# A change to a kernel

A Trainium2 kernel in raw Bass. Each change is traced through the code before it is run; then its result is given, and at the end why.

## The inputs

From the reference program:

~~~python
kernel_name = 'mk_conv_preact_d4_conv_nchw32_r2_b2d618'
~~~

The reference program's inputs, by name, type and shape:

~~~text
x: float32 [4, 32, 256, 256]
L0_conv_weight: float32 [32, 32, 3, 3]
L0_conv_bias: float32 [32]
L1_conv_weights1: float32 [32, 32, 32, 32]
L1_conv_weights2: float32 [32, 32, 32, 32]
L2_conv_conv_w: float32 [32, 32]
L2_conv_conv_b: float32 [32]
L3_conv_conv_w: float32 [1152, 201]
L3_conv_bn_gamma: float32 [1152]
L3_conv_bn_beta: float32 [1152]
L3_conv_bn_mean: float32 [1152]
L3_conv_bn_var: float32 [1152]
~~~

## The kernel

This version passes the check below. Parts that the changes do not touch are left out, as marked.

~~~python
from contextlib import ExitStack
import concourse.bass as bass
from concourse import mybir
ALU = mybir.AluOpType
ACT = mybir.ActivationFunctionType
AX = mybir.AxisListType
F32 = mybir.dt.float32
BF16 = mybir.dt.bfloat16
F32R = mybir.dt.float32r
ds = bass.ds
B, C, H, W = 4, 32, 256, 256
P = 128
HO, WO = H // 2, W // 2
PW = WO + 2
IMG_N = (HO + 2) * PW
MODES = 32
RT = 4
NT = HO // RT
TILE = RT * WO
NPOOL = 5
KW = 52
TAPS3 = 9
FEAT = C * 3
EPS = 1e-5
NCH, CR = 8, 16
CN = CR * WO
L1PE = NT + 8 + 2
NPAIR = NT // 2
RP = 2 * RT
STRIP = (RP + 2) * PW
ARENA = 24064
LINKS = 152
WR_DONE = (1, 0, 4, 6, 2, 3, 5, 7)
WR_DVE = (1, 4, 6)
MIX_ROWS = 20
MAXV = 127.0
MAGIC = 12582912.0
MAX_ROWS = [(0, 0), (0, 2), (2, 0), (2, 2), (1, 0), (1, 2), (0, 1), (2, 1), (1, 1)]
CST = {}
# ... lines 40 to 44 left out
CST_N = _n
def shifts(radius, m, n):
    found = [(d, 2 * d + m - n + radius) for d in (-1, 0, 1)]
    found = [(d, k) for d, k in found if 0 <= k <= 2 * radius]
    return found[0][0], found[0][1], len(found)
def pool_windows(parity):
    return [(i * H // NPOOL - parity + 1) // 2 for i in range(NPOOL)]
def build(nc, x, w0, b0, w2, b2, mixw, w3a, w3b, bn, cst, out):
    with ExitStack() as ctx:
        def sb(name, n, dt=F32):
            return ctx.enter_context(nc.sbuf_tensor(name, [P, n], dt))
        def sem(name):
            return ctx.enter_context(nc.semaphore(name))
# ... lines 58 to 60 left out
        img = sb("img", IMG_N)
        consts = sb("consts", CST_N)
        w0q = sb("w0q", 288, BF16)
        taps0 = sb("taps0", 9 * P, BF16)
        w2r = sb("w2r", P)
        w3h = [sb(f"w3h{k}", 9 * P, F32R) for k in range(2)]
        w3l = [sb(f"w3l{k}", 9 * P, F32R) for k in range(2)]
        bnst = sb("bnst", NT * 6)
        small = sb("small", 160)
        psum = ctx.enter_context(nc.psum_tensor("psum", [P, 8, 512], F32))
        SMALL_BANK = 6
        gn_dram = nc.dram_tensor("gn_dram", (P, IMG_N), F32, kind="Internal").ap()
        mx_dram = nc.dram_tensor("mx_dram", (TAPS3, HO * WO), F32, kind="Internal").ap()
        grid = img[:, :].rearrange("p (r w) -> p r w", w=PW)
        def rows(r, n, c=1, w=WO):
            return grid[:, ds(r, n), c:c + w]
        def tile4(ap):
            return ap.rearrange("p (r w) -> p r w", w=WO)
        def cs(name, p0=0, p1=P):
            return consts[p0:p1, CST[name][0]:CST[name][1]]
        def wk(off, n, p0=0, p1=P):
            return work[p0:p1, off:off + n]
        used = [0]
        def col(n=1):
            used[0] += n
            assert used[0] <= 160
            return small[:, used[0] - n:used[0]]
# ... lines 88 to 95 left out
        zero = sb("zero", 64)
        def wkr(off, n):
            return workr[:, off:off + n]
        xa = [wk(4096 * k, 4096) for k in range(2)]
        junk = [wk(8192 + 2048 * k, 2048).bitcast(BF16) for k in range(2)]
        bnrow = [wk(1152 * k, 1152) for k in range(8)]
        zrow = wk(9216, 1152)
        w3_raw = [wk(12288 + 1152 * k, 1152) for k in range(2)]
        w0f = wk(14592, 288)
        q16 = work[:, 0:IMG_N // 2].bitcast(BF16)
        qgrid = q16.rearrange("p (r w) -> p r w", w=PW)
        ybuf = [wk(8450 + 2048 * k, 2048) for k in range(2)]
# ... lines 108 to 132 left out
        s2_t = wk(11700, 2 * 8 * PW)
        f1_t = wk(13784, 2 * TILE)
        f2_t = wk(14808, 2 * TILE)
        feath = [[wkr(15832 + TILE * (4 * k + f), TILE) for f in range(2)] for k in range(2)]
        featl = [[wkr(15832 + TILE * (4 * k + 2 + f), TILE) for f in range(2)] for k in range(2)]
        pd_t = [wk(19928 + 512 * k, 512) for k in range(6)]
        acc_t = [wk(23000 + 512 * k, 512) for k in range(2)]
        mxt = wk(19928, 512)
        mz = wk(20440, 512)
        s_const, s_fill = sem("s_const"), sem("s_fill")
        s_xa = [sem(f"s_xa{k}") for k in range(2)]
        s_minmax, s_sums = sem("s_minmax"), sem("s_sums")
        s_mom0, s_mom0ps, s_var0, s_root0 = sem("s_mom0"), sem("s_mom0ps"), sem("s_var0"), sem("s_root0")
        s_amax, s_amaxps, s_adiag, s_adps = sem("s_amax"), sem("s_amaxps"), sem("s_adiag"), sem("s_adps")
        s_bnrow, s_bnvar, s_bnroot, s_w3, s_biasrow = (sem("s_bnrow"), sem("s_bnvar"), sem("s_bnroot"),
                                                       sem("s_w3"), sem("s_biasrow"))
# ... lines 149 to 162 left out
        s_gn3, s_gnd = sem("s_gn3"), sem("s_gnd")
        s_mxp, s_mxr, s_mxz, s_mxd = sem("s_mxp"), sem("s_mxr"), sem("s_mxz"), sem("s_mxd")
        s_striph, s_stripl, s_ones = sem("s_striph"), sem("s_stripl"), sem("s_ones")
        s_inr = [sem(f"s_inr{k}") for k in range(2)]
        s_ins, s_inm, s_half, s_fmax, s_hi, s_lo, s_two = (sem("s_ins"), sem("s_inm"), sem("s_half"), sem("s_fmax"),
                                                           sem("s_hi"), sem("s_lo"), sem("s_two"))
        s_y3, s_pd, s_acc = sem("s_y3"), sem("s_pd"), sem("s_acc")
        s_out = [sem(f"s_out{k}") for k in range(2)]
        s_held, s_res, s_ident = sem("s_held"), sem("s_res"), sem("s_ident")
        def hold(eng, s, value):
            eng.wait_ge(s, value)
            eng.sem_inc(s_held, 1)
        V, A, G, T = nc.vector, nc.scalar, nc.gpsimd, nc.tensor
        sbk = psum[:, SMALL_BANK, :]
        class Chain:
            def __init__(self, eng, s, base):
                self.eng, self.s, self.base, self.n = eng, s, base, 0
            def __call__(self, ins):
                self.n += 1
                ins.then_inc(self.s, 1)
                self.eng.wait_ge(self.s, self.base + self.n)
        block = ctx.enter_context(nc.Block())
        @block.sync
        def _(sp):
            for dst, src in ((consts[:, :], cst), (w0f, w0), (b0c, b0), (w2r[:, :], w2), (b2c, b2),
                             (w3_raw[0][0:FEAT + TAPS3, :], w3a), (w3_raw[1][0:FEAT, :], w3b)):
                sp.dma_start(dst, src).then_inc(s_const, 16)
            chunks = x.rearrange("b p (i n) -> p b i n", n=4096)
            sp.sem_inc(s_minmax, 2)
# ... lines 192 to 201 left out
            sp.wait_ge(s_zero, 1)
            sp.dma_start(mx_dram.rearrange("a n -> (a n)").rearrange("(p n) -> p n", p=P), zrow).then_inc(s_mx0, 16)
            sp.wait_ge(s_w3, 1)
            sp.dma_start(w3_raw[0][105:106, :], bnrow[5][96:97, :]).then_inc(s_biasrow, 16)
            sp.wait_ge(s_biasrow, 16)
            sp.wait_ge(s_mx0, 16)
            with sp.Fori(0, B) as b:
                for e in range(NCH):
                    sp.wait_ge(s_res, b * NT + (4 * e + 4))
                    sp.dma_start(rows(1 + CR * e, CR),
                                 x[b, :, CN * e:CN * (e + 1)].rearrange("p (r w) -> p r w", w=WO)
                                 ).then_inc(s_x[e], 16)
                for k in range(2):
                    hold(sp, s_out[k], b * (8 * NT) + 1)
                for k in range(8):
                    if k == 2:
                        hold(sp, s_l1pe, b * L1PE + (NT + 8))
                    if k == 4:
# ... lines 220 to 226 left out
                    for d in range(2):
                        sp.dma_start(mixed2[64 * s:64 * s + 64, 512 * d:512 * d + 512],
                                     mixed[64 * d:64 * d + 64, :]).then_inc(s_dup, 16)
                for e in range(NCH):
                    sp.wait_ge(s_gn3, b * NCH + (e + 1))
                    r0 = 0 if e == 0 else 1 + CR * e
                    r1 = HO + 2 if e == NCH - 1 else 1 + CR * (e + 1)
                    sp.dma_start(gn_dram[:, r0 * PW:r1 * PW], img[:, r0 * PW:r1 * PW]).then_inc(s_gnd, 16)
                byq = gn_dram.rearrange("(q c) n -> c q n", q=4)
                def load_rows(u8):
                    for jj in range(3):
                        m2, off = (0, 1) if jj == 1 else (1, jj // 2)
                        sp.dma_start(
                            s1_t[32 * jj:32 * jj + 32, :].rearrange("p (q n) -> p q n", q=2)[:, :, 0:9 * PW - 2],
                            byq[:, 2 * m2:2 * m2 + 2, ds(u8 * PW + off, 9 * PW - 2)]).then_inc(s_ins, 16)
                    for i in range(3):
                        m1, off = (0, PW) if i == 1 else (1, PW * (i // 2))
                        sp.dma_start(
                            s2_t[32 * i:32 * i + 32, :].rearrange("p (q n) -> p q n", q=2),
                            byq[:, m1:m1 + 3:2, ds(u8 * PW + off, 8 * PW)]).then_inc(s_ins, 16)
                def load_pixels(u8, k):
                    for n in range(4):
                        sp.dma_start(r_t[k][32 * n:32 * n + 32, :].rearrange("p (q n) -> p q n", q=4),
                                     byq[:, :, ds(u8 * PW, 9 * PW)]).then_inc(s_inr[k], 16)
                def load_maxima(u8):
                    sp.dma_start(f1_t[FEAT:FEAT + TAPS3, :], mx_dram[:, ds(u8 * WO, RP * WO)]).then_inc(s_inm, 16)
                def load_next(j, p):
                    u8 = j * (2 * RP) + RP * (p + 1)
                    hold(sp, s_fmax, b * NT + j * 4 + (2 * p + 2))
                    load_rows(u8)
                    hold(sp, s_pd, b * (9 * NT) + j * 36 + (18 * p + 18))
                    load_pixels(u8, (p + 1) % 2)
                    hold(sp, s_hi, b * (2 * NT) + j * 8 + (4 * p + 4))
                    hold(sp, s_lo, b * (2 * NT) + j * 8 + (4 * p + 4))
                    load_maxima(u8)
                hold(sp, s_gnd, b * (16 * NCH) + 16 * NCH)
                load_rows(0)
                load_pixels(0, 0)
                sp.wait_ge(s_mxz, b + 1)
                for n, (i, jj) in enumerate(MAX_ROWS):
                    q, r0, c0 = 2 * (jj != 1) + (i != 1), int(i == 0), int(jj == 0)
                    sp.dma_start(mx_dram[n].rearrange("(r w) -> r w", w=WO)[r0:HO, c0:WO],
                                 mz[0:HO - r0, q * WO:q * WO + WO - c0]).then_inc(s_mxd, 16)
                hold(sp, s_mxd, b * (16 * TAPS3) + 16 * TAPS3)
                sp.wait_ge(s_ones, b + 1)
                load_maxima(0)
                with sp.Fori(0, NPAIR // 2 - 1) as j:
                    load_next(j, 0)
                    load_next(j, 1)
# ... lines 276 to 279 left out
        def _(pe):
            def bank(n):
                return psum[:, n, :]
            def image_row(r):
                return img[:, r * PW + 1:r * PW + 1 + WO]
            pe.sem_inc(s_t0, 2)
            pe.wait_ge(s_const, 16 * 7)
            pe.wait_ge(s_mom0, 1)
            T.matmul(sbk[:, 0:8], cs("group"), st8, start=True, stop=True).then_inc(s_mom0ps, 1)
            pe.wait_ge(s_amax, 1)
            T.transpose(sbk[0:2, 128:256], amax2, cs("ident")).then_inc(s_amaxps, 1)
            pe.wait_ge(s_adiag, 1)
            T.matmul(sbk[:, 256:258], ones_row[0:2, :], adiag[0:2, :], start=True, stop=True).then_inc(s_adps, 1)
            pe.wait_ge(s_biasrow, 16)
            def group_stats(b, g):
                pe.wait_ge(s_gnin, b * 3 + (g + 1))
                T.matmul(sbk[:, 0:2], cs("group"), mv, start=True, stop=True).then_inc(s_gnps, 1)
            with pe.Fori(0, B) as b:
                with pe.Fori(0, NCH) as e:
                    for v in range(4):
                        if v == 0:
                            pe.wait_ge(s_q, b * (NCH + 1) + e + 1)
                        if v == 3:
                            pe.wait_ge(s_q, b * (NCH + 1) + e + 2)
                        pe.wait_ge(s_t0, b * NT + e * 4 + (v + 1))
                        for s in range(9):
                            mm = T.matmul(bank(v % 2), taps0[:, P * s:P * s + P],
                                          qgrid[:, ds(e * CR + (v * RT + s // 3), RT), s % 3:s % 3 + WO],
                                          start=(s == 0), stop=(s == 8))
                        mm.then_inc(s_conv0, 1)
                group_stats(b, 0)
                pe.wait_ge(s_x1, b * NT + (NT + 2))
                for g in range(NT):
                    if g >= 4:
                        pe.wait_ge((s_l1act, s_l1dve)[g % 2], b * 20 + (g // 2 - 1))
                    for r in range(RT):
                        mm = T.transpose(bank(2 + g % 4)[:, P * r:P * r + P], image_row(RT * g + r + 1), cs("ident"))
                    mm.then_inc(s_l1pe, 1)
                dw = cs("dftw").rearrange("p (m f) -> p m f", m=2)
                for g in range(8):
# ... lines 320 to 325 left out
                    for c in range(8):
                        for m2 in range(2):
                            at = (64 * m2 + 32 * m1 + c0 + c) * HO
                            mm = T.matmul(bank(2 + g % 4)[:, 64 * c:64 * c + 64], xt[:, at:at + HO], dw[:, m2, :],
                                          start=(m2 == 0), stop=(m2 == 1))
                    mm.then_inc(s_l1pe, 1)
                pe.wait_ge(s_row, b + 1)
                T.matmul(sbk[:, 64:96], lrow[0:C, 0:128], cs("ident", 0, C)[:, 0:C], start=True, stop=True)
# ... lines 334 to 375 left out
                with pe.Fori(0, NT // 4) as j:
                    for v in range(4):
# ... lines 378 to 382 left out
                        for s in range(9):
                            r0, c0 = (v % 2) * RT + s // 3, s % 3
                            for n, (wt, img_part) in enumerate(((taps2h, hi), (taps2h, lo), (taps2l, hi))):
                                mm = T.matmul(bank(2 + v), wt[:, P * s:P * s + P],
                                              img_part[:, r0:r0 + RT, c0:c0 + WO],
                                              start=(s + n == 0), stop=(s + n == 10))
                        mm.then_inc(s_conv2, 1)
                group_stats(b, 2)
                for g in range(NT):
                    if g % 4 == 0:
                        pe.wait_ge(s_gn3, b * NCH + (g // 4 + 1))
                    if g >= 2:
                        pe.wait_ge(s_mxr, b * NT + (g - 1))
                    for r in range(RT):
                        mm = T.transpose(bank(4 + g % 2)[:, P * r:P * r + P], image_row(RT * g + r + 1), cs("ident"))
                    mm.then_inc(s_mxp, 1)
                pe.wait_ge(s_mxr, b * NT + NT)
                for q in range(4):
                    mm = T.transpose(bank(4)[:, P * q:P * q + P], mxt[:, P * q:P * q + P], cs("ident"))
                mm.then_inc(s_mxp, 1)
                with pe.Fori(0, NT // 2) as j:
                    for k in range(2):
                        pe.wait_ge(s_hi, b * (2 * NT) + j * 4 + (2 * k + 2))
                        pe.wait_ge(s_lo, b * (2 * NT) + j * 4 + (2 * k + 2))
                        for n in range(9):
                            m = 9 * k + n
                            pe.wait_ge(s_pd, b * (9 * NT) + j * 18 + (m + 13))
                            for f, kr in ((0, FEAT + TAPS3 + 1), (1, FEAT)):
                                for i, (wt, ft) in enumerate(((w3h, feath), (w3h, featl), (w3l, feath))):
                                    mm = T.matmul(bank(m % 6), wt[f][0:kr, P * n:P * n + P], ft[k][f][0:kr, :],
                                                  start=(f + i == 0), stop=(f + i == 3))
                            mm.then_inc(s_y3, 1)
        @block.scalar
        def _(act):
            act.sem_inc(s_ident, 1)
            act.sem_inc(s_res, NT)
            with act.Fori(0, B) as b:
                for i in range(4):
                    act.wait_ge(s_xa[i % 2], b * 32 + (16 * (i // 2) + 16))
                    act.wait_ge(s_ident, b * 4 + (i + 1))
                    A.activation(junk[0], xa[i % 2], ACT.Identity, accum_out=sm[:, ds(b * 4 + i, 1)]).then_inc(s_ident, 1)
                    act.wait_ge(s_sums, b * 4 + (i + 2))
                    A.activation(junk[1], xa[i % 2], ACT.Square, accum_out=sq[:, ds(b * 4 + i, 1)]).then_inc(s_sums, 1)
            act.wait_ge(s_var0, 1)
            A.activation(sd0, ve0, ACT.Sqrt).then_inc(s_root0, 1)
            act.wait_ge(s_bnvar, 1)
            A.activation(bnrow[4], bnrow[3], ACT.Sqrt).then_inc(s_bnroot, 1)
            def root(b, g):
                act.wait_ge(s_ve, b * 3 + (g + 1))
                A.activation(sd, ve, ACT.Sqrt).then_inc(s_sd, 1)
            with act.Fori(0, B) as b:
# ... lines 434 to 454 left out
                def clear(r0, r1, half):
                    p0 = 64 * half
                    A.copy(gsp[p0:p0 + 64, r0:r1, 64 - p0:128 - p0],
                           zero[p0:p0 + 64, :].unsqueeze(1).to_broadcast([64, r1 - r0, 64])).then_inc(s_gz, 1)
# ... lines 459 to 465 left out
                for g in range(16):
                    act.wait_ge(s_inv, b * 16 + (g + 1))
                    A.copy(gsp[0:64, :, 0:64].rearrange("p r (m o) -> p o m r", m=2)[:, 2 * g:2 * g + 2, :, :],
                           psum[0:64, 2 + g % 4, :].rearrange("p (o m r) -> p o m r", o=2, m=2)).then_inc(s_inva, 1)
                root(b, 1)
                act.wait_ge(s_fsp, b + 1)
                for h in range(2):
                    A.copy(fbc[:, 400 * h:400 * h + 400], psum[:, 4 + h, 0:400]).then_inc(s_fbc, 1)
                def strip_high(r, k):
                    A.copy(striph[k], img[:, ds(r * PW, STRIP)]).then_inc(s_striph, 1)
                strip_high(0, 0)
                strip_high(RP, 1)
# ... lines 478 to 483 left out
                for e in range(NCH):
                    A.activation(rows(1 + CR * e, CR), rows(1 + CR * e, CR), ACT.Identity, bias=nmr, scale=rstd
                                 ).then_inc(s_gn3, 1)
                act.wait_ge(s_mxp, b * (NT + 1) + (NT + 1))
                A.copy(mz, psum[:, 4, :]).then_inc(s_mxz, 1)
                def high(j, k, free=True):
                    if free:
                        act.wait_ge(s_y3, b * (9 * NT) + j * 18 + (9 * k - 9))
                    for f, (src, kr) in enumerate(((f1_t, FEAT + TAPS3 + 1), (f2_t, FEAT))):
                        act.wait_ge(s_fmax, b * NT + j * 2 + (f + 1))
                        if f == 0:
                            act.wait_ge(s_inm, b * (16 * NPAIR) + j * 16 + 16)
                        A.copy(feath[k][f][0:kr, :], src[0:kr, TILE * k:TILE * k + TILE]).then_inc(s_hi, 1)
                def restore(j, k):
                    act.wait_ge(s_out[k], b * (8 * NT) + j * 16 + 1)
                    A.activation(tile4(acc_t[k]), rows(j * (2 * RT) + (k * RT + 1), RT),
                                 ACT.Identity, bias=mom[:, 0:1], scale=std).then_inc(s_res, 1)
                def store(j, k):
                    act.wait_ge(s_acc, b * (8 * NT) + j * 16 + (8 * k + 16))
                    act.dma_start(out[b, :, ds(j * (2 * TILE) + k * TILE, TILE)], acc_t[k]).then_inc(s_out[k], 16)
                for k in range(2):
                    high(0, k, free=False)
# ... lines 506 to 514 left out
        def _(pool):
            pool.sem_inc(s_acc, 8)
            pool.sem_inc(s_out[0], 1)
            pool.sem_inc(s_out[1], 1)
            G.memset(ones_row[:, :], 1.0).then_inc(s_fill, 1)
            G.memset(zero[:, :], 0.0).then_inc(s_fill, 1)
            G.memset(taps0[:, :], 0.0).then_inc(s_fill, 1)
            G.memset(img[:, :], 0.0).then_inc(s_fill, 1)
            pool.wait_ge(s_minmax, 2 + 16)
            pool.wait_ge(s_sums, 2 + 16)
            G.memset(zrow, 0.0).then_inc(s_zero, 1)
            with pool.Fori(0, B) as b:
                hold(pool, s_spec, b + 1)
                with pool.Fori(0, 2) as j:
                    for k in range(8):
                        if k not in WR_DVE:
                            pool.wait_ge(s_w[k], b * 32 + j * 16 + 16)
                            G.tensor_tensor(wr[k], wr[k], spec, ALU.mult).then_inc(s_prod, 1)
                with pool.Fori(0, NT // 2) as j:
                    for k in range(2):
                        for n in range(1, 9):
                            if n == 1:
                                pool.wait_ge(s_two, b * NT + j * 2 + (k + 1))
                                pool.wait_ge(s_res, b * NT + j * 2 + (NT + k + 1))
                            else:
                                pool.wait_ge(s_pd, b * (9 * NT) + j * 18 + (9 * k + n + 19))
                                pool.wait_ge(s_acc, b * (8 * NT) + j * 16 + (8 * k + n + 7))
                            G.tensor_tensor(acc_t[k], acc_t[k], pd_t[(9 * k + n) % 6], ALU.add).then_inc(s_acc, 1)
        @block.vector
        def _(v):
# ... lines 545 to 548 left out
            with v.Fori(0, B) as b:
                for i in range(4):
                    v.wait_ge(s_xa[i % 2], b * 32 + (16 * (i // 2) + 16))
                    V.tensor_reduce(mx[:, ds(b * 4 + i, 1)], xa[i % 2], AX.X, ALU.max)
                    V.tensor_reduce(mn[:, ds(b * 4 + i, 1)], xa[i % 2], AX.X, ALU.min).then_inc(s_minmax, 1)
            v.wait_ge(s_minmax, 2 + 16)
            v.wait_ge(s_sums, 2 + 16)
            v.wait_ge(s_const, 16 * 7)
            v.wait_ge(s_fill, 4)
            def by_batch(ap):
                return ap.rearrange("p (b i) -> p b i", i=4)
            def rsqrt(link, r, var, root, t):
                link(V.reciprocal(r, root))
                link(V.tensor_tensor(t, r, r, ALU.mult))
                link(V.tensor_tensor(t, t, var, ALU.mult))
                link(V.tensor_scalar(t, t, -0.5, 1.5, ALU.mult, ALU.add))
                link(V.tensor_tensor(r, r, t, ALU.mult))
# ... lines 566 to 568 left out
            pre(V.tensor_reduce(st8[:, 4:8], by_batch(sq), AX.X, ALU.add))
            V.tensor_scalar(st8, st8, 1.0 / (HO * WO), None, ALU.mult).then_inc(s_mom0, 1)
            v.wait_ge(s_mom0ps, 1)
            pre(V.tensor_copy(mu0, sbk[:, 0:4]))
            pre(V.tensor_tensor(ve0, mu0, mu0, ALU.mult))
            pre(V.tensor_tensor(ve0, sbk[:, 4:8], ve0, ALU.subtract))
            V.tensor_scalar(ve0, ve0, 0.0, EPS, ALU.max, ALU.add).then_inc(s_var0, 1)
            v.wait_ge(s_root0, 1)
            rsqrt(pre, rs0, ve0, sd0, a0)
# ... lines 578 to 585 left out
            V.tensor_scalar(adiag[0:2, :], cs("ident", 0, 2)[:, 0:2], tmp1[0:2, :], None, ALU.mult).then_inc(s_adiag, 1)
# ... lines 587 to 598 left out
            def place_taps(taps, radius, one):
                ts = taps.rearrange("p (dy dx n o) -> p dy dx n o", dy=3, dx=3, n=4)
                for m2 in range(2):
                    for m1 in range(2):
                        for n2 in range(2):
                            for n1 in range(2):
                                dy, ky, ny = shifts(radius, m1, n1)
                                dx, kx, nx = shifts(radius, m2, n2)
                                p0 = 64 * m2 + 32 * m1
                                last = one(ts[p0:p0 + 32, dy + 1:dy + 1 + ny, dx + 1:dx + 1 + nx, 2 * n2 + n1, :],
                                           p0, ky, ny, kx, nx)
                return last
# ... lines 611 to 623 left out
            V.scalar_tensor_tensor(out=bnrow[5], in0=bnrow[1], scalar=1.0 / TAPS3, in1=bnrow[7],
                                   op0=ALU.mult, op1=ALU.subtract).then_inc(s_w3, 1)
            v.wait_ge(s_biasrow, 16)
            for f, kr in ((0, n + 1), (1, FEAT)):
                pre(V.tensor_copy(w3h[f][0:kr, :], w3_raw[f][0:kr, :]))
                pre(V.tensor_tensor(w3l[f][0:kr, :], w3_raw[f][0:kr, :], w3h[f][0:kr, :].bitcast(F32), ALU.subtract))
            v.wait_ge(s_mx0, 16)
            with v.Fori(0, B) as b:
                link = Chain(v, s_link, b * LINKS)
                def group_norm(g):
                    link(V.bn_aggr(mv, bnst[:, :]))
                    link(V.tensor_tensor(tmp1, mv[:, 0:1], mv[:, 0:1], ALU.mult))
                    V.tensor_tensor(mv[:, 1:2], mv[:, 1:2], tmp1, ALU.add).then_inc(s_gnin, 1)
                    v.wait_ge(s_gnps, b * 3 + (g + 1))
                    link(V.tensor_copy(mom, sbk[:, 0:2]))
                    link(V.tensor_tensor(tmp1, mom[:, 0:1], mom[:, 0:1], ALU.mult))
                    link(V.tensor_tensor(ve, mom[:, 1:2], tmp1, ALU.subtract))
                    V.tensor_scalar(ve, ve, 0.0, EPS, ALU.max, ALU.add).then_inc(s_ve, 1)
                    v.wait_ge(s_sd, b * 3 + (g + 1))
                    rsqrt(link, rstd, ve, sd, tmp1)
                def stats(r, t):
                    link_n = bnst[:, ds(t * 6, 6)] if not isinstance(t, int) else bnst[:, 6 * t:6 * t + 6]
                    return V.bn_stats(link_n, rows(r, RT))
                V.tensor_copy(ab[:, 0:1], a0[:, ds(b, 1)])
                V.tensor_copy(ab[:, 1:2], o0[:, ds(b, 1)]).then_inc(s_ab, 1)
                V.memset(qgrid[:, 0:HO + 2:HO + 1, :], 0.0)
                V.memset(qgrid[:, 1:HO + 1, 0:PW:PW - 1], 0.0)
# ... lines 651 to 785 left out
                def strip_low(r, k, u):
                    v.wait_ge(s_striph, b * (NT // 2) + u + 1)
                    V.tensor_tensor(stripl[k], img[:, ds(r * PW, STRIP)], striph[k].bitcast(F32), ALU.subtract
                                    ).then_inc(s_stripl, 1)
# ... lines 790 to 809 left out
                link(V.tensor_tensor(nmr, mom[:, 0:1], rstd, ALU.mult))
                V.tensor_scalar(nmr, nmr, -1.0, None, ALU.mult).then_inc(s_rstd, 1)
                mx_rq = mxt.rearrange("p (q r) -> p r q", q=4)
                with v.Fori(0, NT // 2) as j:
                    for k in range(2):
                        v.wait_ge(s_mxp, b * (NT + 1) + j * 2 + (k + 1))
                        V.tensor_reduce(mx_rq[:, ds(j * (2 * RT) + k * RT, RT), :],
                                        psum[:, 4 + k, :].rearrange("p (r q c) -> p r q c", r=RT, q=4), AX.X, ALU.max
                                        ).then_inc(s_mxr, 1)
                V.memset(f1_t[96:128, :], 1.0).then_inc(s_ones, 1)
                s1 = s1_t.rearrange("p (m r w) -> p m r w", m=2, w=PW)
                s2 = s2_t.rearrange("p (m r w) -> p m r w", m=2, w=PW)
                f1, f2 = tile4(f1_t[0:FEAT, :]), tile4(f2_t[0:FEAT, :])
                def maxima(j, p, step):
                    base = b * NT + j * 4 + 2 * p
                    if step == 0:
                        v.wait_ge(s_ins, b * (96 * NPAIR) + j * 192 + (96 * p + 96))
                        V.tensor_tensor(f1, s1[0:FEAT, 1, 0:RP, 0:WO], s1[0:FEAT, 0, 1:RP + 1, 0:WO], ALU.max
                                        ).then_inc(s_half, 1)
                    if step == 1:
                        V.tensor_tensor(f2, s2[0:FEAT, 1, :, 0:WO], s2[0:FEAT, 0, :, 1:WO + 1], ALU.max
                                        ).then_inc(s_half, 1)
                    if step == 2:
                        v.wait_ge(s_half, base + 1)
                        V.tensor_tensor(f1, f1, s1[0:FEAT, 1, 1:RP + 1, 0:WO], ALU.max).then_inc(s_fmax, 1)
                    if step == 3:
                        v.wait_ge(s_half, base + 2)
                        V.tensor_tensor(f2, f2, s2[0:FEAT, 1, :, 1:WO + 1], ALU.max).then_inc(s_fmax, 1)
                def low(j, p, k, f):
                    kr = (FEAT + TAPS3 + 1, FEAT)[f]
                    v.wait_ge(s_hi, b * (2 * NT) + j * 8 + (4 * p + 2 * k + f + 1))
                    V.tensor_tensor(featl[k][f][0:kr, :], (f1_t, f2_t)[f][0:kr, TILE * k:TILE * k + TILE],
                                    feath[k][f][0:kr, :].bitcast(F32), ALU.subtract).then_inc(s_lo, 1)
                def pair(j, p, more=True):
                    rv = r_t[p].rearrange("p (q r w) -> p q r w", q=4, w=PW)
                    v.wait_ge(s_inr[p], b * (32 * NPAIR) + j * 64 + 64)
                    for m in range(18):
                        k, n = divmod(m, 9)
                        i, jj = divmod(n, 3)
                        q, y0, x0 = 2 * (jj != 1) + (i != 1), int(i > 0) + RT * k, int(jj > 0)
                        v.wait_ge(s_y3, b * (9 * NT) + j * 36 + (18 * p + m + 1))
                        k6, n6 = divmod(m - 6, 9)
                        if n6 == 0:
                            v.wait_ge(s_two, b * NT + j * 4 + (2 * p + k6 + 1))
                        else:
                            v.wait_ge(s_acc, b * (8 * NT) + j * 32 + (16 * p + 8 * k6 + n6 + 8))
                        V.scalar_tensor_tensor(
                            out=tile4(pd_t[m % 6]), in0=tile4(psum[:, m % 6, :]), scalar=0.0,
                            in1=rv[:, q, y0:y0 + RT, x0:x0 + WO], op0=ALU.max, op1=ALU.mult).then_inc(s_pd, 1)
                        if n == 2:
                            v.wait_ge(s_pd, b * (9 * NT) + j * 36 + (18 * p + 9 * k + 20))
                            two = pd_t[(9 * k + 1) % 6]
                            V.tensor_tensor(two, pd_t[(9 * k) % 6], two, ALU.add).then_inc(s_two, 1)
                        if m in (0, 1):
                            low(j, p, 1, m)
                        if more and m in (3, 4, 5, 6):
                            if m == 3:
                                v.wait_ge(s_lo, b * (2 * NT) + j * 8 + (4 * p + 4))
                            maxima(j, p + 1, m - 3)
                        if more and m in (10, 12):
                            low(j, p + 1, 0, m // 2 - 5)
                for step in range(4):
                    maxima(0, 0, step)
                for f in range(2):
                    low(0, 0, 0, f)
                with v.Fori(0, NPAIR // 2 - 1) as j:
# ... lines 876 to 881 left out
def _tables():
    import numpy as np
    t = np.zeros((P, CST_N), np.float64)
    def put(name, a):
        t[0:a.shape[0], CST[name][0]:CST[name][1]] = a
# ... lines 887 to 902 left out
    put("phase", np.concatenate([np.tile(even, (64, 1)), np.tile(odd, (64, 1))]))
# ... lines 904 to 906 left out
    put("idftw", np.tile(np.concatenate([np.cos(a), np.sin(a)]), (2, 1)))
# ... lines 908 to 931 left out
def kernel(x, L0_conv_weight, L0_conv_bias, L1_conv_weights1, L1_conv_weights2, L2_conv_conv_w, L2_conv_conv_b,
# ... lines 933 to 936 left out
    def tiled(a, n):
        return np.tile(np.asarray(a), n)
    xj = np.asarray(x).reshape(B, C, HO, 2, WO, 2).transpose(0, 5, 3, 1, 2, 4).reshape(B, P, HO * WO)
    w0 = np.tile(np.asarray(L0_conv_weight).transpose(1, 2, 3, 0).reshape(C, 9 * C), (4, 1))
    w2 = np.tile(np.asarray(L2_conv_conv_w).transpose(1, 0), (4, 4))
    b0 = np.tile(np.asarray(L0_conv_bias).reshape(C, 1), (4, 1))
    b2 = np.tile(np.asarray(L2_conv_conv_b).reshape(C, 1), (4, 1))
    mw = np.concatenate([np.asarray(L1_conv_weights1), np.asarray(L1_conv_weights2)], 2)
    mw = mw.reshape(C, 2, 16, 2 * MODES, MODES).transpose(1, 3, 2, 0, 4).reshape(P, 16 * C * MODES)
    def columns(a):
        return a.reshape(a.shape[0], C, TAPS3, 2, 2).transpose(0, 2, 4, 3, 1).reshape(a.shape[0], -1)
# ... lines 948 to 952 left out
    ins = {"x": xj, "w0": w0, "b0": b0, "w2": w2, "b2": b2, "mixw": mw, "w3a": w3[rows_a], "w3b": w3[rows_b],
           "bn": bn, "cst": _tables()}
    nc = bacc.Bacc("TRN2", target_bir_lowering=False, num_devices=1)
    arrays, args = {}, []
    for name, a in ins.items():
        a = np.ascontiguousarray(a)
        arrays[f"in_{name}"] = a
        args.append(nc.dram_tensor(f"in_{name}", a.shape, mybir.dt.from_np(a.dtype), kind="ExternalInput").ap())
    args.append(nc.dram_tensor("out_x", (B, P, HO * WO), F32, kind="ExternalOutput").ap())
# ... lines 962 to 965 left out
~~~

## The check

Each version is built for the chip and then run in the instruction-level simulator with its race detector on. The run must end, and the outputs must be finite and agree with the reference within bounds. A version can fail by a data race, a semaphore race, a deadlock, NaN or inf, wrong values, a read of memory that it has not written, or a refusal by the build. The simulator fills memory that was never written with NaN and refuses most reads of bytes that still belong to an earlier tile.

## Change 1, to the kernel above

~~~diff
--- before.py
+++ after.py
@@ -63,14 +63,13 @@
         w0q = sb("w0q", 288, BF16)
         taps0 = sb("taps0", 9 * P, BF16)
         w2r = sb("w2r", P)
-        w3h = [sb(f"w3h{k}", 9 * P, F32R) for k in range(2)]
-        w3l = [sb(f"w3l{k}", 9 * P, F32R) for k in range(2)]
+        w5 = [sb(f"w5_{n}", 9 * P, F32R) for n in range(5)]
         bnst = sb("bnst", NT * 6)
         small = sb("small", 160)
         psum = ctx.enter_context(nc.psum_tensor("psum", [P, 8, 512], F32))
         SMALL_BANK = 6
         gn_dram = nc.dram_tensor("gn_dram", (P, IMG_N), F32, kind="Internal").ap()
-        mx_dram = nc.dram_tensor("mx_dram", (TAPS3, HO * WO), F32, kind="Internal").ap()
+        mx_dram = nc.dram_tensor("mx_dram", (3 * TAPS3, HO * WO), F32, kind="Internal").ap()
         grid = img[:, :].rearrange("p (r w) -> p r w", w=PW)
         def rows(r, n, c=1, w=WO):
             return grid[:, ds(r, n), c:c + w]
@@ -99,9 +98,11 @@
         xa = [wk(4096 * k, 4096) for k in range(2)]
         junk = [wk(8192 + 2048 * k, 2048).bitcast(BF16) for k in range(2)]
         bnrow = [wk(1152 * k, 1152) for k in range(8)]
-        zrow = wk(9216, 1152)
-        w3_raw = [wk(12288 + 1152 * k, 1152) for k in range(2)]
-        w0f = wk(14592, 288)
+        zrow = wk(9216, 3 * 1152)
+        w3_raw = [wk(16384 + 1152 * k, 1152) for k in range(2)]
+        w0f = wk(18688, 288)
+        w3_hi = [wkr(18976 + 1152 * k, 1152) for k in range(2)]
+        w3_lo = [wkr(21280 + 1152 * k, 1152) for k in range(2)]
         q16 = work[:, 0:IMG_N // 2].bitcast(BF16)
         qgrid = q16.rearrange("p (r w) -> p r w", w=PW)
         ybuf = [wk(8450 + 2048 * k, 2048) for k in range(2)]
@@ -133,12 +134,11 @@
         s2_t = wk(11700, 2 * 8 * PW)
         f1_t = wk(13784, 2 * TILE)
         f2_t = wk(14808, 2 * TILE)
-        feath = [[wkr(15832 + TILE * (4 * k + f), TILE) for f in range(2)] for k in range(2)]
-        featl = [[wkr(15832 + TILE * (4 * k + 2 + f), TILE) for f in range(2)] for k in range(2)]
+        xh, xl, yl, zh = ([wkr(15832 + TILE * (4 * k + n), TILE) for k in range(2)] for n in range(4))
         pd_t = [wk(19928 + 512 * k, 512) for k in range(6)]
         acc_t = [wk(23000 + 512 * k, 512) for k in range(2)]
         mxt = wk(19928, 512)
-        mz = wk(20440, 512)
+        mz = wkr(20440, 3 * 512)
         s_const, s_fill = sem("s_const"), sem("s_fill")
         s_xa = [sem(f"s_xa{k}") for k in range(2)]
         s_minmax, s_sums = sem("s_minmax"), sem("s_sums")
@@ -164,7 +164,9 @@
         s_mxp, s_mxr, s_mxz, s_mxd = sem("s_mxp"), sem("s_mxr"), sem("s_mxz"), sem("s_mxd")
         s_striph, s_stripl, s_ones = sem("s_striph"), sem("s_stripl"), sem("s_ones")
         s_inr = [sem(f"s_inr{k}") for k in range(2)]
-        s_ins, s_inm, s_half, s_fmax, s_hi, s_lo, s_two = (sem("s_ins"), sem("s_inm"), sem("s_half"), sem("s_fmax"),
+        s_odd = [sem(f"s_odd{k}") for k in range(2)]
+        s_w5, s_parts, s_gn0, s_mxl = sem("s_w5"), sem("s_parts"), sem("s_gn0"), sem("s_mxl")
+        s_ins, s_half, s_fmax, s_hi, s_lo, s_two = (sem("s_ins"), sem("s_half"), sem("s_fmax"),
                                                            sem("s_hi"), sem("s_lo"), sem("s_two"))
         s_y3, s_pd, s_acc = sem("s_y3"), sem("s_pd"), sem("s_acc")
         s_out = [sem(f"s_out{k}") for k in range(2)]
@@ -203,8 +205,22 @@
             sp.dma_start(mx_dram.rearrange("a n -> (a n)").rearrange("(p n) -> p n", p=P), zrow).then_inc(s_mx0, 16)
             sp.wait_ge(s_w3, 1)
             sp.dma_start(w3_raw[0][105:106, :], bnrow[5][96:97, :]).then_inc(s_biasrow, 16)
-            sp.wait_ge(s_biasrow, 16)
             sp.wait_ge(s_mx0, 16)
+            def assemble():
+                hi, lo = w3_hi, w3_lo
+                for n, p0, src, r0, r1 in (
+                        (0, 0, hi[0], 0, 96), (0, 96, hi[1], 0, 32),
+                        (1, 0, lo[0], 0, 96), (1, 96, lo[1], 0, 32),
+                        (2, 0, hi[0], 0, 96), (2, 96, lo[1], 32, 64),
+                        (3, 0, hi[1], 0, 96), (3, 96, lo[1], 64, 96),
+                        (4, 32, hi[1], 32, 96),
+                        (4, 96, hi[0], 96, 105), (4, 105, hi[0], 96, 105),
+                        (4, 114, lo[0], 96, 105),
+                        (4, 123, hi[0], 105, 106), (4, 124, lo[0], 105, 106)):
+                    sp.dma_start(w5[n][p0:p0 + r1 - r0, :].bitcast(F32), src[r0:r1, :].bitcast(F32)
+                                 ).then_inc(s_w5, 16)
+            sp.wait_ge(s_parts, 1)
+            assemble()
             with sp.Fori(0, B) as b:
                 for e in range(NCH):
                     sp.wait_ge(s_res, b * NT + (4 * e + 4))
@@ -213,6 +229,7 @@
                                  ).then_inc(s_x[e], 16)
                 for k in range(2):
                     hold(sp, s_out[k], b * (8 * NT) + 1)
+                sp.wait_ge(s_w5, 16 * 14)
                 for k in range(8):
                     if k == 2:
                         hold(sp, s_l1pe, b * L1PE + (NT + 8))
@@ -227,11 +244,6 @@
                     for d in range(2):
                         sp.dma_start(mixed2[64 * s:64 * s + 64, 512 * d:512 * d + 512],
                                      mixed[64 * d:64 * d + 64, :]).then_inc(s_dup, 16)
-                for e in range(NCH):
-                    sp.wait_ge(s_gn3, b * NCH + (e + 1))
-                    r0 = 0 if e == 0 else 1 + CR * e
-                    r1 = HO + 2 if e == NCH - 1 else 1 + CR * (e + 1)
-                    sp.dma_start(gn_dram[:, r0 * PW:r1 * PW], img[:, r0 * PW:r1 * PW]).then_inc(s_gnd, 16)
                 byq = gn_dram.rearrange("(q c) n -> c q n", q=4)
                 def load_rows(u8):
                     for jj in range(3):
@@ -248,28 +260,41 @@
                     for n in range(4):
                         sp.dma_start(r_t[k][32 * n:32 * n + 32, :].rearrange("p (q n) -> p q n", q=4),
                                      byq[:, :, ds(u8 * PW, 9 * PW)]).then_inc(s_inr[k], 16)
-                def load_maxima(u8):
-                    sp.dma_start(f1_t[FEAT:FEAT + TAPS3, :], mx_dram[:, ds(u8 * WO, RP * WO)]).then_inc(s_inm, 16)
+                def load_maxima(t4, k):
+                    sp.dma_start(zh[k][96:96 + 3 * TAPS3, :].bitcast(F32), mx_dram[:, ds(t4 * WO, TILE)]
+                                 ).then_inc(s_odd[k], 16)
                 def load_next(j, p):
                     u8 = j * (2 * RP) + RP * (p + 1)
                     hold(sp, s_fmax, b * NT + j * 4 + (2 * p + 2))
                     load_rows(u8)
                     hold(sp, s_pd, b * (9 * NT) + j * 36 + (18 * p + 18))
                     load_pixels(u8, (p + 1) % 2)
-                    hold(sp, s_hi, b * (2 * NT) + j * 8 + (4 * p + 4))
-                    hold(sp, s_lo, b * (2 * NT) + j * 8 + (4 * p + 4))
-                    load_maxima(u8)
-                hold(sp, s_gnd, b * (16 * NCH) + 16 * NCH)
-                load_rows(0)
+                    for k in range(2):
+                        hold(sp, s_y3, b * (9 * NT) + j * 36 + (18 * p + 9 * k + 9))
+                        load_maxima(u8 + RT * k, k)
+                for e in range(NCH):
+                    sp.wait_ge(s_gn3, b * NCH + (e + 1))
+                    r0 = 0 if e == 0 else 1 + CR * e
+                    r1 = HO + 2 if e == NCH - 1 else 1 + CR * (e + 1)
+                    sp.dma_start(gn_dram[:, r0 * PW:r1 * PW], img[:, r0 * PW:r1 * PW]
+                                 ).then_inc(s_gn0 if e == 0 else s_gnd, 16)
+                    if e == 3:
+                        hold(sp, s_gn0, b * 16 + 16)
+                        load_rows(0)
                 load_pixels(0, 0)
-                sp.wait_ge(s_mxz, b + 1)
+                sp.wait_ge(s_mxz, b * 2 + 2)
+                sp.wait_ge(s_mxl, b + 1)
+                planes = mx_dram.rearrange("(v n) (r w) -> n r v w", n=TAPS3, w=WO)
                 for n, (i, jj) in enumerate(MAX_ROWS):
                     q, r0, c0 = 2 * (jj != 1) + (i != 1), int(i == 0), int(jj == 0)
-                    sp.dma_start(mx_dram[n].rearrange("(r w) -> r w", w=WO)[r0:HO, c0:WO],
-                                 mz[0:HO - r0, q * WO:q * WO + WO - c0]).then_inc(s_mxd, 16)
+                    sp.dma_start(planes[n, r0:HO, :, c0:WO],
+                                 mz.bitcast(F32).rearrange("p (v q w) -> p v q w", v=3, q=4)[0:HO - r0, :, q, 0:WO - c0]
+                                 ).then_inc(s_mxd, 16)
+                hold(sp, s_ones, b * 2 + 2)
                 hold(sp, s_mxd, b * (16 * TAPS3) + 16 * TAPS3)
-                sp.wait_ge(s_ones, b + 1)
-                load_maxima(0)
+                for k in range(2):
+                    load_maxima(RT * k, k)
+                hold(sp, s_gnd, b * (16 * (NCH - 1)) + 16 * (NCH - 1))
                 with sp.Fori(0, NPAIR // 2 - 1) as j:
                     load_next(j, 0)
                     load_next(j, 1)
@@ -309,6 +334,7 @@
                         mm.then_inc(s_conv0, 1)
                 group_stats(b, 0)
                 pe.wait_ge(s_x1, b * NT + (NT + 2))
+                pe.wait_ge(s_w5, 16 * 14)
                 for g in range(NT):
                     if g >= 4:
                         pe.wait_ge((s_l1act, s_l1dve)[g % 2], b * 20 + (g // 2 - 1))
@@ -391,26 +417,26 @@
                 for g in range(NT):
                     if g % 4 == 0:
                         pe.wait_ge(s_gn3, b * NCH + (g // 4 + 1))
-                    if g >= 2:
-                        pe.wait_ge(s_mxr, b * NT + (g - 1))
+                    if g >= 4:
+                        pe.wait_ge(s_mxr, b * NT + (g - 3))
                     for r in range(RT):
-                        mm = T.transpose(bank(4 + g % 2)[:, P * r:P * r + P], image_row(RT * g + r + 1), cs("ident"))
+                        mm = T.transpose(bank(2 + g % 4)[:, P * r:P * r + P], image_row(RT * g + r + 1), cs("ident"))
                     mm.then_inc(s_mxp, 1)
                 pe.wait_ge(s_mxr, b * NT + NT)
                 for q in range(4):
-                    mm = T.transpose(bank(4)[:, P * q:P * q + P], mxt[:, P * q:P * q + P], cs("ident"))
+                    mm = T.transpose(bank(0)[:, P * q:P * q + P], mxt[:, P * q:P * q + P], cs("ident"))
                 mm.then_inc(s_mxp, 1)
                 with pe.Fori(0, NT // 2) as j:
                     for k in range(2):
-                        pe.wait_ge(s_hi, b * (2 * NT) + j * 4 + (2 * k + 2))
+                        pe.wait_ge(s_hi, b * (5 * NT) + j * 10 + (5 * k + 5))
                         pe.wait_ge(s_lo, b * (2 * NT) + j * 4 + (2 * k + 2))
+                        pe.wait_ge(s_odd[k], b * (8 * NT) + j * 16 + 16)
                         for n in range(9):
                             m = 9 * k + n
                             pe.wait_ge(s_pd, b * (9 * NT) + j * 18 + (m + 13))
-                            for f, kr in ((0, FEAT + TAPS3 + 1), (1, FEAT)):
-                                for i, (wt, ft) in enumerate(((w3h, feath), (w3h, featl), (w3l, feath))):
-                                    mm = T.matmul(bank(m % 6), wt[f][0:kr, P * n:P * n + P], ft[k][f][0:kr, :],
-                                                  start=(f + i == 0), stop=(f + i == 3))
+                            for i, (ft, kr) in enumerate(((xh, P), (xh, P), (xl, P), (yl, P), (zh, 125))):
+                                mm = T.matmul(bank(m % 6), w5[i][0:kr, P * n:P * n + P], ft[k][0:kr, :],
+                                              start=(i == 0), stop=(i == 4))
                             mm.then_inc(s_y3, 1)
         @block.scalar
         def _(act):
@@ -485,15 +511,16 @@
                     A.activation(rows(1 + CR * e, CR), rows(1 + CR * e, CR), ACT.Identity, bias=nmr, scale=rstd
                                  ).then_inc(s_gn3, 1)
                 act.wait_ge(s_mxp, b * (NT + 1) + (NT + 1))
-                A.copy(mz, psum[:, 4, :]).then_inc(s_mxz, 1)
+                A.copy(mz[:, 0:512], psum[:, 0, :]).then_inc(s_mxz, 1)
+                A.copy(mz[:, 1024:1536], psum[:, 0, :]).then_inc(s_mxz, 1)
                 def high(j, k, free=True):
                     if free:
                         act.wait_ge(s_y3, b * (9 * NT) + j * 18 + (9 * k - 9))
-                    for f, (src, kr) in enumerate(((f1_t, FEAT + TAPS3 + 1), (f2_t, FEAT))):
-                        act.wait_ge(s_fmax, b * NT + j * 2 + (f + 1))
-                        if f == 0:
-                            act.wait_ge(s_inm, b * (16 * NPAIR) + j * 16 + 16)
-                        A.copy(feath[k][f][0:kr, :], src[0:kr, TILE * k:TILE * k + TILE]).then_inc(s_hi, 1)
+                    act.wait_ge(s_fmax, b * NT + j * 2 + 2)
+                    at = slice(TILE * k, TILE * k + TILE)
+                    for dst, p0, src, r0, r1 in ((xh, 0, f1_t, 0, 96), (zh, 0, f2_t, 0, 96), (xh, 96, f2_t, 0, 32),
+                                                 (xl, 96, f2_t, 32, 64), (yl, 96, f2_t, 64, 96)):
+                        A.copy(dst[k][p0:p0 + r1 - r0, :], src[r0:r1, at]).then_inc(s_hi, 1)
                 def restore(j, k):
                     act.wait_ge(s_out[k], b * (8 * NT) + j * 16 + 1)
                     A.activation(tile4(acc_t[k]), rows(j * (2 * RT) + (k * RT + 1), RT),
@@ -518,6 +545,7 @@
             pool.sem_inc(s_out[1], 1)
             G.memset(ones_row[:, :], 1.0).then_inc(s_fill, 1)
             G.memset(zero[:, :], 0.0).then_inc(s_fill, 1)
+            G.memset(w5[4][0:32, :].bitcast(F32), 0.0).then_inc(s_fill, 1)
             G.memset(taps0[:, :], 0.0).then_inc(s_fill, 1)
             G.memset(img[:, :], 0.0).then_inc(s_fill, 1)
             pool.wait_ge(s_minmax, 2 + 16)
@@ -554,7 +582,7 @@
             v.wait_ge(s_minmax, 2 + 16)
             v.wait_ge(s_sums, 2 + 16)
             v.wait_ge(s_const, 16 * 7)
-            v.wait_ge(s_fill, 4)
+            v.wait_ge(s_fill, 5)
             def by_batch(ap):
                 return ap.rearrange("p (b i) -> p b i", i=4)
             def rsqrt(link, r, var, root, t):
@@ -625,8 +653,10 @@
                                    op0=ALU.mult, op1=ALU.subtract).then_inc(s_w3, 1)
             v.wait_ge(s_biasrow, 16)
             for f, kr in ((0, n + 1), (1, FEAT)):
-                pre(V.tensor_copy(w3h[f][0:kr, :], w3_raw[f][0:kr, :]))
-                pre(V.tensor_tensor(w3l[f][0:kr, :], w3_raw[f][0:kr, :], w3h[f][0:kr, :].bitcast(F32), ALU.subtract))
+                pre(V.tensor_copy(w3_hi[f][0:kr, :], w3_raw[f][0:kr, :]))
+                ins = V.tensor_tensor(w3_lo[f][0:kr, :], w3_raw[f][0:kr, :], w3_hi[f][0:kr, :].bitcast(F32), ALU.subtract)
+            ins.then_inc(s_parts, 1)
+            v.wait_ge(s_parts, 1)
             v.wait_ge(s_mx0, 16)
             with v.Fori(0, B) as b:
                 link = Chain(v, s_link, b * LINKS)
@@ -810,13 +840,14 @@
                 link(V.tensor_tensor(nmr, mom[:, 0:1], rstd, ALU.mult))
                 V.tensor_scalar(nmr, nmr, -1.0, None, ALU.mult).then_inc(s_rstd, 1)
                 mx_rq = mxt.rearrange("p (q r) -> p r q", q=4)
-                with v.Fori(0, NT // 2) as j:
-                    for k in range(2):
-                        v.wait_ge(s_mxp, b * (NT + 1) + j * 2 + (k + 1))
-                        V.tensor_reduce(mx_rq[:, ds(j * (2 * RT) + k * RT, RT), :],
-                                        psum[:, 4 + k, :].rearrange("p (r q c) -> p r q c", r=RT, q=4), AX.X, ALU.max
+                with v.Fori(0, NT // 4) as j:
+                    for k in range(4):
+                        v.wait_ge(s_mxp, b * (NT + 1) + j * 4 + (k + 1))
+                        V.tensor_reduce(mx_rq[:, ds(j * (4 * RT) + k * RT, RT), :],
+                                        psum[:, 2 + k, :].rearrange("p (r q c) -> p r q c", r=RT, q=4), AX.X, ALU.max
                                         ).then_inc(s_mxr, 1)
-                V.memset(f1_t[96:128, :], 1.0).then_inc(s_ones, 1)
+                for k in range(2):
+                    V.memset(zh[k][96:128, :].bitcast(F32), 1.0).then_inc(s_ones, 1)
                 s1 = s1_t.rearrange("p (m r w) -> p m r w", m=2, w=PW)
                 s2 = s2_t.rearrange("p (m r w) -> p m r w", m=2, w=PW)
                 f1, f2 = tile4(f1_t[0:FEAT, :]), tile4(f2_t[0:FEAT, :])
@@ -836,10 +867,10 @@
                         v.wait_ge(s_half, base + 2)
                         V.tensor_tensor(f2, f2, s2[0:FEAT, 1, :, 1:WO + 1], ALU.max).then_inc(s_fmax, 1)
                 def low(j, p, k, f):
-                    kr = (FEAT + TAPS3 + 1, FEAT)[f]
-                    v.wait_ge(s_hi, b * (2 * NT) + j * 8 + (4 * p + 2 * k + f + 1))
-                    V.tensor_tensor(featl[k][f][0:kr, :], (f1_t, f2_t)[f][0:kr, TILE * k:TILE * k + TILE],
-                                    feath[k][f][0:kr, :].bitcast(F32), ALU.subtract).then_inc(s_lo, 1)
+                    low_, high_, src = ((xl, xh, f1_t), (yl, zh, f2_t))[f]
+                    v.wait_ge(s_hi, b * (5 * NT) + j * 20 + (10 * p + 5 * k + f + 1))
+                    V.tensor_tensor(low_[k][0:FEAT, :], src[0:FEAT, TILE * k:TILE * k + TILE],
+                                    high_[k][0:FEAT, :].bitcast(F32), ALU.subtract).then_inc(s_lo, 1)
                 def pair(j, p, more=True):
                     rv = r_t[p].rearrange("p (q r w) -> p q r w", q=4, w=PW)
                     v.wait_ge(s_inr[p], b * (32 * NPAIR) + j * 64 + 64)
@@ -865,11 +896,17 @@
                         if more and m in (3, 4, 5, 6):
                             if m == 3:
                                 v.wait_ge(s_lo, b * (2 * NT) + j * 8 + (4 * p + 4))
+                                v.wait_ge(s_hi, b * (5 * NT) + j * 20 + (10 * p + 10))
                             maxima(j, p + 1, m - 3)
                         if more and m in (10, 12):
                             low(j, p + 1, 0, m // 2 - 5)
-                for step in range(4):
-                    maxima(0, 0, step)
+                maxima(0, 0, 0)
+                maxima(0, 0, 1)
+                v.wait_ge(s_mxz, b * 2 + 1)
+                V.tensor_tensor(mz[:, 512:1024], psum[:, 0, :], mz[:, 0:512].bitcast(F32), ALU.subtract
+                                ).then_inc(s_mxl, 1)
+                maxima(0, 0, 2)
+                maxima(0, 0, 3)
                 for f in range(2):
                     low(0, 0, 0, f)
                 with v.Fori(0, NPAIR // 2 - 1) as j:
~~~

### Trace

Step 1. Hunks, in order.
- w3h/w3l (4 × 1152 words) become w5 (5 × 1152); mx_dram grows from 9 to 27 rows.
- zrow is 9216..12672; w3_raw 16384..18688; w0f 18688..18976; w3_hi 18976..21280; w3_lo 21280..23584.
- xh, xl, yl, zh take 15832..19928; mz is 20440..21976, F32R.
- New semaphores s_odd[2], s_w5, s_parts, s_gn0, s_mxl; s_inm is gone.
- SP: 14 assembling DMAs, load_maxima per tile, gn_dram stores moved and split between s_gn0 and s_gnd, load_rows(0) after chunk 3, three planes of maxima.
- PE: transposes in banks 2..5, final one in bank 0, five matmuls per tap.
- ACT: two mz copies, five copies per high.
- Pool: memset of w5[4] rows 0..31; s_fill becomes 5.
- DVE: w3_hi/w3_lo, four-bank reduce, memset of zh, low, the wait at m==3, mz middle part.

Step 2. Space. The growth is 1152 words, 4608 bytes. CST_N and some allocations are left out, so no total can be formed. Inside the arena the highest end is 23584, below 24064.

Step 3. Set-up overlays. bnrow ends at 9216 where zrow starts; zrow is written after `pool.wait_ge(s_sums, 2 + 16)`, when junk (to 12288) is dead. xa ends at 8192. w3_raw, w0f, w3_hi and w3_lo are disjoint from all these. zrow length: 27 × 16384 / 128 = 3456 = 3 × 1152. ybuf and qgrid end at 12546, overlapping zrow, and DVE still waits `s_mx0` before the batches.

Step 4. Assembly. The bias row 105 arrives by the DMA on s_biasrow; DVE waits for it, then writes w3_hi[0] rows 0..105. w3_lo[0] carries no increment of its own. Do the DMAs see it? The final subtract, later on the same DVE queue, increments s_parts; the Trainium skill's VectorE page says the next op does not start until the pipe is empty, and its PSUM page calls the queue strict FIFO. SP waits s_parts. The list holds 2+2+2+2+1+2+1+2 = 14 entries, matching `16 * 14`. w5[0..3] are filled 0..127; w5[4] gets 0..31 by memset, then 32..95, 96..104, 105..113, 114..122, 123, 124, exactly the 125 rows read. The memset reaches PE through s_fill 5, s_parts and s_w5.

Step 5. May anything overwrite 18976..23584 while those DMAs read? SP waits s_w5 before the weight loads, and PE waits it before the layer-1 transposes. The conv0 buffers `ybuf` and `qgrid` end at 12546. Some layer-1 buffers are in left-out lines, so only the printed gates can be judged.

Step 6. Algebra. xh = [f1 hi, f2 hi 0..31] meets hi and lo weights in w5[0], w5[1]. xl = [f1 lo, f2 hi 32..63] meets [hi0, lo1 32..63]. yl = [f2 lo, f2 hi 64..95] meets [hi1, lo1 64..95]. zh rows 32..95 supply f2 hi × hi1, rows 0..31 are times zero. Each hi·hi, hi·lo and lo·hi occurs once. Maxima: planes hi, lo, hi meet hi, hi, lo; rows 123 and 124 are 1.0 against bias hi and lo. Complete. start at i==0 and stop at i==4 frame one group per bank.

Step 7. F32R bytes. ACT and DVE write hi and lo through F32R views; DMAs move them bitcast to F32 on both sides, so SP needs no cast. Constants 0.0 and 1.0 are exact. ACT copies to partition 96 from 0, 32 and 64 cover 32 partitions each. Whether the builder objects to bitcast producers is not stated by the printed code or by the Trainium skill.

Step 8. gn_dram. After e==3 SP holds s_gn0 ≥ 16b+16; chunk 0 is rows 0..16. load_rows(0) touches at most 9·PW words, rows 0..8, and load_pixels(0,0) the same. All later reads follow the hold on s_gnd ≥ 112b+112, seven chunks. s1_t and s2_t are overwritten earlier than before: s_gn3 needs group 3 statistics, so conv2 has read its strips by then.

Step 9. Transposes. g=4 waits s_mxr ≥ 1, g=31 waits 28: each is the reduce of g-4 in the same bank. The DVE loop has 8 × 4 trips and writes columns 16j+4k, last 124..127. The final transpose to bank 0 follows s_mxr = 32; bank 0's conv0 result was consumed long before GN3.

Step 10. mz. ACT copies 0..511 and 1024..1535, s_mxz 2b+1 and 2b+2. DVE waits 2b+1, then reads bank 0 and the first part. Is its bank read ordered with ACT's second read of bank 0? No semaphore orders them. Both only read, so no datum is at stake in a memory race; the Trainium skill's PSUM page does list read against read on one bank × quadrant as a collision on silicon. By time: after the last reduce, DVE does two memsets of 512 and two maxima of 1024 elements, about 3.2 µs, while PE's four transposes plus two ACT copies of 512 take near 2.2 µs. They do not meet on that estimate, though it is not a guarantee. The risk stays open.

Step 11. mz consumers. SP waits s_mxz 2b+2 and s_mxl b+1, then stores shapes [HO-r0, 3, WO-c0] on both sides. mz overlaps pd_t[1..3]; the first pd write needs s_y3, which needs s_odd, issued after `hold(sp, s_mxd, ...)`. The same chain keeps PE's tap 0 off bank 0 until both readers finish. Border zeros remain in all three planes.

Step 12. zh rows 96..127. The memsets give s_ones 2b+2, held before load_maxima. Reload of zh[k] follows s_y3 at 18p+9k+9, its last reading tap. s_odd[k]: 16 loads × 16 = 256 = 8·NT per batch; PE waits 16j+16. No later load is issued before PE passed the earlier wait.

Step 13. s_hi: 32 tiles × 5 = 160 = 5·NT. PE waits 5, 10, and at j=15 k=1, 160. low waits +1 (xh) and +2 (zh), matching the first two copies. At m==3 the wait for 10p+10 protects f2_t from maxima; the k=1 copies need s_y3 of the preceding pair and s_fmax of maxima that DVE has already issued, so no cycle. SP issues load_rows before holding s_y3, and DVE reaches those taps on already issued rows.

Step 14. Forecast: counts, coverage and reuse close. The riskiest new access is bank 0 read by ACT and DVE together; writers are kept away by the s_mxz/s_mxl, s_mxd, s_odd chain, and only a read-against-read check could object. The change should pass.

Verdict before the run: it passes the check (chance of passing: 71 in 100).

### Result

The version failed with a data race.

~~~text
PsumBankConflict: PSUM bank conflict (core 0): DVE READ(psum) and the earlier Activation READ(psum) both use PSUM bank 0, partitions 0-31, and nothing orders them: the earlier instruction is Activation instruction #145 and engine DVE is only synchronized with Activation instructions through #144.
Prior Instruction I-2446 : ACT TensorCopy out=[dt.float32r@workr_49_set+21464:[[24064, 128], [1, 512]]] in=[dt.float32@psum_set:[[4096, 128], [1, 512]]]  update:S[s_mxz]++1
Current Instruction I-4100 : DVE TensorTensor wait:S[s_mxz]>=R[DVE_tmp_4097] out=[dt.float32r@workr_49_set+20952:[[24064, 128], [1, 512]]] in=[dt.float32@psum_set:[[4096, 128], [1, 512]], dt.float32@workr_49_set+20440:[[24064, 128], [1, 512]]] op=AluOpType.subtract  update:S[s_mxl]++1
~~~

## Trying a fix

Step 10 left this open. DVE's subtract reads PSUM bank 0 after `b * 2 + 1`, covering only ACT's copy into `mz[:, 0:512]`; Activation #145 is the copy into `mz[:, 1024:1536]`. The repair must make the subtract follow both reads, which raising its existing wait does.

~~~diff
--- before.py
+++ after.py
@@ -903,5 +903,5 @@
                 maxima(0, 0, 0)
                 maxima(0, 0, 1)
-                v.wait_ge(s_mxz, b * 2 + 1)
+                v.wait_ge(s_mxz, b * 2 + 2)
                 V.tensor_tensor(mz[:, 512:1024], psum[:, 0, :], mz[:, 0:512].bitcast(F32), ALU.subtract
                                 ).then_inc(s_mxl, 1)
~~~

ACT raises `s_mxz` twice per batch, so `b * 2 + 2` is reached only when both copies have finished, and DVE is then the sole reader of bank 0. The second copy waits for nothing from DVE, so no cycle arises. SP already waits for that count, and `s_mxl` still keeps later writers away. The remaining risk is a fault after this point, in `high`, the `s_odd` loads or the values, which the first run may not have reached. Chance of passing: 79 in 100.

The patched version passed the check.

The run confirms that waiting for both of ACT's increments orders the subtract after both reads of bank 0, and that the check finds no second fault behind the conflict; the patched version was not run on a chip. The patch cures the fault and keeps the whole change. It gives up only the overlap of DVE's subtract with ACT's second copy. No other printed place needs the same repair. The text before the run said that the repair must make the subtract follow both reads. The other order would also do: ACT could wait for `s_mxl` at `b + 1` before its second copy. Nor does the second copy wait for nothing from DVE: both copies follow DVE's reduces through `s_mxr` and `s_mxp`. Those reduces come before the subtract, so there is still no cycle.

## Why change 1 failed

The rule is the one on the Trainium skill's PSUM page: two engines may not use one bank and quadrant at once, read against read included. Before the change, a single ACT copy read the bank of the final transpose and DVE did not read that result. DVE's earlier reduces in that bank were ordered before it through `s_mxr`, PE's transposes and `s_mxp`.

A chip is exposed too: that page measured ScalarE-read with VectorE-read collisions as error 1004 with mostly wrong read data when the accesses overlap in time. Whether they overlap here is not run.

The trace in hindsight. Step 10 found the pair and then let it go: "Both only read, so no datum is at stake in a memory race". The check reports the conflict as a data race, and the page cited in that step says colliding reads mostly get wrong data. The step had already written "No semaphore orders them", which decides the case; an estimate of durations cannot. Step 14 called it the riskiest access and still forecast a pass.

The time estimate also left out `v.wait_ge(s_ins, ...)`. That wait could only put DVE's read later, and it orders nothing against ACT's second copy.

Step 2 named 23584 as the highest end inside the arena. That is the end of w3_lo only: `acc_t` reaches 23000 + 2 × 512 = 24024, which is still below 24064, so nothing overflows.

Step 4 leaned on DVE's pipeline drain for the unsignalled w3_lo[0]. The skill's VectorE page calls the drain a start-to-start gap and not a data-visibility fence. The other half of the step's argument carries it: the later subtract on the same in-order queue signals s_parts, and the patched version passed with that order.

To carry over. When a change makes two engines access one PSUM bank and quadrant, go through every pair of their accesses, reads included, and require semaphores to order each pair one way or the other. Where one wait is to order an access after several of the other engine's, count the increments and see that it covers them all. A timing estimate does not replace that wait.
